# A change to a kernel

A Trainium2 kernel in raw Bass. Each change is traced through the code before it is run; then its result is given, and at the end why.

## The inputs

From the reference program:

~~~python
kernel_name = 'mk_metaformer_d2_conv_nhwc512_r4_a82363'
~~~

The reference program's inputs, by name, type and shape:

~~~text
x: float32 [16, 16, 16, 128]
L0_conv_Wq: float32 [128, 64]
L0_conv_bq: float32 [64]
L0_conv_Wk: float32 [128, 64]
L0_conv_bk: float32 [64]
L0_conv_Wv: float32 [128, 64]
L0_conv_bv: float32 [64]
L0_conv_Wr: float32 [64, 128]
L0_conv_br: float32 [128]
L0_ffn_Wg: float32 [128, 8]
L0_ffn_W1: float32 [8, 128, 512]
L0_ffn_b1: float32 [8, 512]
L0_ffn_W2: float32 [8, 512, 128]
L0_ffn_b2: float32 [8, 128]
L1_conv_kernel: float32 [3, 3, 16, 128]
L1_conv_bias: float32 [128]
L1_ffn_W1: float32 [512, 128]
L1_ffn_b1: float32 [512]
L1_ffn_W2: float32 [512, 512]
L1_ffn_b2: float32 [512]
L1_ffn_W3: float32 [128, 512]
L1_ffn_b3: float32 [128]
~~~

## The kernel

This version passes the check below. Parts that the changes do not touch are left out, as marked.

~~~python
from contextlib import ExitStack
import concourse.bass as bass
from concourse import mybir
F32 = mybir.dt.float32
F16 = mybir.dt.float16
BF16 = mybir.dt.bfloat16
ACT = mybir.ActivationFunctionType
ALU = mybir.AluOpType
AX = mybir.AxisListType
B, HW, C = 16, 16, 128
NPOS = HW * HW
TOK = B * NPOS
# ... lines 13 to 19 left out
MC = HID // 128
# ... lines 21 to 28 left out
SCALE_U = 2.0 ** 16
COEF = (DT / 2, DT, DT / 6)
COEF_OF = (0, 0, 1, 2)
# ... lines 32 to 47 left out
S_OUT = S_CONV + 2 * B
# ... lines 49 to 51 left out
OG = B // OGB
S_PLAIN = S_OUT + OG
# ... lines 54 to 56 left out
SPREAD, OFFSET, FULL_AT = 344, 0, 2 * B
# ... lines 58 to 63 left out
def build(nc, scores, x, wkq, wv, wr, bkq, bv, br, wg, w1, b1, w2, b2, ck, cb, r1, r2, r3, r3n, rb1, rb2, rb3, ident,
          iota, sel_e, out):
    ctx = ExitStack()
    with ctx:
        def sb(name, shape, dt=F32):
            return ctx.enter_context(nc.sbuf_tensor(name, shape, dt))
        def sem(name):
            return ctx.enter_context(nc.semaphore(name))
# ... lines 72 to 105 left out
        W1HL, W2HL = sb("W1HL", [128, 2 * NE * HID], F16), sb("W2HL", [128, 2 * NE * HID], F16)
# ... lines 107 to 112 left out
        G = sb("G", [128, 4096])
# ... lines 114 to 117 left out
        G16 = G[:, 0:2048].bitcast(F16).rearrange("p (h m n) -> p h m n", h=2, m=MC)
        GH, GL = G16[:, 0], G16[:, 1]
        GF = G[:, 2048:3072].rearrange("p (a n) -> p a n", a=2)
        TMP, SC = G[:, 3072:3584], G[:, 3584:4096]
# ... lines 122 to 126 left out
        NH = NHL[:, 0:TOK // 2].bitcast(F16)
        NL = NHL[:, TOK // 2:TOK].bitcast(F16)
# ... lines 129 to 131 left out
        NPF, NPH, NPL = (a.rearrange("p (y x) -> p y x", y=PAD) for a in
                         (G[:, 0:PADDED], G[:, PADDED:3 * PADDED // 2].bitcast(F16),
                          G[:, 3 * PADDED // 2:2 * PADDED].bitcast(F16)))
        CKH, CKL = sb("CKH", [128, TAPS * 128], F16), sb("CKL", [128, TAPS * 128], F16)
        PNH, PNL = sb("PNH", [128, PT], F16), sb("PNL", [128, PT], F16)
# ... lines 137 to 139 left out
        PGH = SQ[:, 0, :].bitcast(F16)[:, 0:2 * MC * PT].rearrange("p (a n) -> p a n", a=2)
        PGL = SQ[:, 1, :].bitcast(F16)[:, 0:2 * MC * PT].rearrange("p (a n) -> p a n", a=2)
        PACC = SD[:, 0, :].rearrange("p (e n) -> p e n", e=NE)
        PMO = sb("PMO", [128, PT])
        RH2, RL2 = sb("RH2", [128, MC, MC, 128], F16), sb("RL2", [128, MC, MC, 128], F16)
        RH3, RL3 = sb("RH3", [128, MC, 128], F16), sb("RL3", [128, MC, 128], F16)
        RHU = sb("RHU", [128, 3, MC, MC, 128], F16)
        RLU = sb("RLU", [128, 3, MC, MC, 128], F16)
        IDU, IDV = sb("IDU", [128, 128], BF16), sb("IDV", [128, 128], BF16)
# ... lines 149 to 151 left out
        CW = sb("CW", [128, MC, B])
        CI = sb("CI", [128, 4, MC, 2, B], F16)
        R1K = sb("R1K", [128, HID])
        UI = sb("UI", [128, MC, 2, B], F16)
        AI = sb("AI", [128, MC, 2, B], F16)
        UT = sb("UT", [128, MC, 2, B], F16)
        US = sb("US", [128, MC * B])
        VS = sb("VS", [128, MC * B])
        FS = sb("FS", [128, MC * B])
        Y = sb("Y", [128, B])
        YB = sb("YB", [128, B])
        UNSCALE = sb("UNSCALE", [128, B])
        HA, HB = sb("HA", [128, MC, 2, B], F16), sb("HB", [128, MC, 2, B], F16)
        HSS = sb("HSS", [128, MC, 2, B], F16)
        XIN = N[:, :].rearrange("p (t q c) -> p t q c", t=NT, q=QT)
        YS = N[:, :].rearrange("p (b s) -> p b s", b=B)
        PSUM = ctx.enter_context(nc.psum_tensor("PSUM", [128, 8, 512], F32))
        PS = [PSUM[:, i] for i in range(8)]
        PA, PB = PS[0:2], PS[2:4]
        SF = PS[4][:, 2 * MC * B:3 * MC * B]
        id_in, w_in, rk_in, mw_in, ck_in = (sem(k) for k in ("id_in", "w_in", "rk_in", "mw_in", "ck_in"))
        x_in = [sem(f"x_in{t}") for t in range(NT)]
        ck_zero, consts, w_hi, u_hi, w_lo = (sem(k) for k in ("ck_zero", "consts", "w_hi", "u_hi", "w_lo"))
        x_tr, x_c = sem("x_tr"), sem("x_c")
        ln_mean, ln_dev, ln_sq, ln_var, ln_log, ln_sd, ln_out = (
            sem("ln_" + k) for k in ("mean", "dev", "sq", "var", "log", "sd", "out"))
        at_pk, at_pv, at_kq, at_v, at_mk, at_mv, at_exp = (sem("at_" + k) for k in ("pk", "pv", "kq", "v", "mk", "mv", "exp"))
        at_tr, at_tk, at_prod, at_rp, at_gd, at_gds = (sem("at_" + k) for k in ("tr", "tk", "prod", "rp", "gd", "gds"))
        at_o, at_ot, at_y, at_x = (sem("at_" + k) for k in ("o", "ot", "y", "x"))
        g_l, g_v, g_e, g_ss, g_st, g_stc, g_sc = (sem("g_" + k) for k in ("l", "v", "e", "ss", "st", "stc", "sc"))
        pm_n, pm_s, pm_h, pm_g, pm_hi, pm_lo, pm_w, pm_e, pm_x, pm_ln, cv_p = (
            sem("pm_" + k) for k in ("n", "s", "h", "g", "hi", "lo", "w", "e", "x", "ln", "conv"))
        n_hi, n_lo, st_out, sc_in = (sem(k) for k in ("n_hi", "n_lo", "st_out", "sc_in"))
        mo_h, mo_hi, mo_f, mo_lo, mo_acc, mo_y, mo_x = (sem("mo_" + k) for k in ("h", "hi", "f", "lo", "acc", "y", "x"))
        b1e, b2e, b2s = sem("b1e"), sem("b2e"), sem("b2s")
        st_mean, st_dev, st_sq, st_var = (sem("st_" + k) for k in ("mean", "dev", "sq", "var"))
        cn_v, cn_s, cn_f, cn_h, cn_l, np_zero = (sem(k) for k in ("cn_v", "cn_s", "cn_f", "cn_h", "cn_l", "np_zero"))
        cv_p2, cv_y, cv_x = sem("cv_p2"), sem("cv_y"), sem("cv_x")
        rk_13, w13_out, rk_g0, rk_us = sem("rk_13"), sem("w13_out"), sem("rk_g0"), sem("rk_us")
        rk_p, rk_r, rk_hi, rk_f, rk_lo = (sem("rk_" + k) for k in ("p", "r", "hi", "f", "lo"))
        rk_u0, rk_ai, rk_uh, rk_u = (sem("rk_" + k) for k in ("u0", "ai", "uh", "u"))
        rk_s, rk_hs, rk_k, rk_yd, rk_y, rk_ys = (sem("rk_" + k) for k in ("s", "hs", "k", "yd", "y", "ys"))
        sp_p, sp_r, sp_hi, sp_f, sp_lo = ([sem(f"sp_{k}{g}") for g in range(3)] for k in ("p", "r", "hi", "f", "lo"))
        def split_count(s, j, lay):
            return 8 * (s - S_PLAIN) + 2 * j + lay
        SIXTEEN_AT = (0, SPREAD, TILE, 2 * TILE + 4 * B)
        COPY_STRIDE = (4 * B, 4 * B, 2 * B, 2 * B)
        def flat(lay):
            return PSUM[:, 5 * lay:5 * lay + 3].rearrange("p k n -> p (k n)")
        def repeated(lay, m, width, copies):
            return flat(lay)[:, bass.ds(SIXTEEN_AT[m], copies * COPY_STRIDE[m])].rearrange("p (w x) -> p w x", w=copies)[:, :, 0:width]
        def spread(lay, column):
            flat = PSUM[:, 5 * lay:5 * lay + 3].rearrange("p k n -> p (k n)")[:, column:column + MC * SPREAD]
# ... lines 205 to 210 stand in the diff
            return bass.ts(2 * i + par, TILE)
        SMALL = [(WKQ[:, :], wkq), (WV[:, :], wv), (WR[:, :], wr), (BKQ[:, :], bkq),
                 (BV[:, :], bv), (BR[:, :], br), (WG[:, :], wg), (B1[:, :], b1), (B2[:, :], b2),
                 (CB[:, :], cb), (IOTA[:, :], iota), (SELE[:, :, :], sel_e)]
        ODE = [(RB1[:, :], rb1), (RB2[:, :], rb2), (RB3[:, :], rb3), (R1K[:, :], r1), (R2F, r2), (R3F, r3), (R3N, r3n)]
        flat_w, quarters = "p e m n -> p (e m n)", "p (q n) -> p q n"
        def quarter(q):
            parts = [(W1H.rearrange(flat_w), W1L.rearrange(flat_w), W1F, SCALE_M),
                     (W2H.rearrange(flat_w), W2L.rearrange(flat_w), W2F, SCALE_M),
                     (RH2[:].rearrange(flat_w), RL2[:].rearrange(flat_w), R2F, SCALE_V),
                     (RH3[:].rearrange("p m n -> p (m n)"), RL3[:].rearrange("p m n -> p (m n)"), R3F, DT / 6 * SCALE_Y),
                     (CKH[:, :], CKL[:, :], CK[:, :, :].rearrange("p t n -> p (t n)"), SCALE_C)]
            return [(*(a.rearrange(quarters, q=4)[:, bass.ds(q, 1)] for a in p[:3]), p[3]) for p in parts]
        def fused_quarter(q):
            return [(*(a[:, c, bass.ds(q, 1)].rearrange("p k m n -> p k (m n)") for a in (RHU, RLU)),
                     W13F[:, bass.ds(q, 1)], SCALE_U * COEF[c]) for c in range(3)]
        SCRATCH = scores[:, :].rearrange("(t e) n -> e t n", e=NE)
        def corner(a):
            return a.rearrange("p (b y x) -> p b y x", b=B, y=HW)[:, :, 0:2, 0:2]
        def inside(a):
            return a[:, 1:HW + 1, 1:HW + 1]
        def corners(a):
            return a.rearrange("p (b y x) -> p b y x", b=B, y=2)
        def count(s, j, layer, h):
            return 16 * s + 4 * j + 2 * layer + h + 1
        def half_images(a, g, h):
            return a[:, bass.ts(g, OGB * NPOS)].rearrange("p (b h n) -> p b h n", b=OGB, h=2)[:, :, h]
        def half_rows(g, h):
            return out[bass.ts(g, OGB * NPOS), :].rearrange("(b h p) c -> p b h c", b=OGB, h=2)[:, :, h]
        FIRST_SUM = DD[:, 0:OGB * 128].rearrange("p (b n) -> p b n", b=OGB)
        def second_sum(g):
            return DD[:, bass.ts(g + 1, OGB * 128)].rearrange("p (b n) -> p b n", b=OGB)
        def out_blocks(g, h):
            return LV.rearrange("p (h n) -> p h n", h=2)[:, h, bass.ts(g, OGB * 128)]
        def moe_round(step, expert, i, late=True):
            def beside(slot):
                if late:
                    expert(i, slot + SLOTS)
                expert(i + 1, slot)
            for r in range(SPG):
                step(SPG * (i + 1) + 1 + r, False, beside, r)
        def moe_tail(step, expert):
            step(S_TAIL, False, lambda slot: expert(GROUPS - 1, slot + SLOTS))
        @block.sync
        def _(sp):
            sp.dma_start(ID[:, :], ident).then_inc(id_in, 16)
            for t in range(NT):
                sp.dma_start(XIN[:, t], x[t * TILE:(t + 1) * TILE, :].rearrange("(q p) c -> p q c", p=128)).then_inc(x_in[t], 16)
# ... lines 259 to 272 left out
            sp.dma_start(SC, scores[0:1, :].partition_broadcast(128)).then_inc(sc_in, 16)
            with sp.Fori(1, GROUPS) as g:
                sp.wait_ge(mo_y, PIECES * g)
                sp.dma_start(SC, scores[bass.ds(g, 1), :].partition_broadcast(128)).then_inc(sc_in, 16)
# ... lines 277 to 284 left out
        def _(gp):
            nc.gpsimd.memset(CK[:, :, :], 0.0).then_inc(ck_zero, 1)
            g = nc.gpsimd
            gp.wait_ge(rk_in, 16 * len(ODE))
            gp.wait_ge(mw_in, 32)
            gp.wait_ge(ck_in, 16 * 8)
# ... lines 291 to 294 left out
            gp.wait_ge(ln_out, 2 * NT)
            gp.wait_ge(w_lo, 4)
            gp.wait_ge(g_ss, 1)
            g.tensor_copy(NH, N[:, :]).then_inc(n_hi, 1)
            gp.wait_ge(n_hi, 1)
            for t in range(NT):
                r = g.tensor_tensor(NL[:, bass.ts(t, TILE)], N[:, bass.ts(t, TILE)], NH[:, bass.ts(t, TILE)], ALU.subtract)
            r.then_inc(n_lo, 1)
            gp.wait_ge(rk_y, 1)
            gp.wait_ge(n_lo, 1)
            nc.gpsimd.tensor_copy(YS[:, :, 0], Y[:, :]).then_inc(rk_ys, 1)
            def base_low(s):
                gp.wait_ge(rk_u, 4 * s + 3)
                g.tensor_tensor(AI[:, :, 1], VS[:, :].rearrange("p (m b) -> p m b", m=MC), AI[:, :, 0], ALU.subtract).then_inc(rk_ai, 1)
            def store(s):
                gp.wait_ge(rk_y, s + 1)
                g.tensor_tensor(YS[:, :, bass.ds(s, 1)], YB[:, :].unsqueeze(2), UNSCALE[:, :].unsqueeze(2), ALU.mult).then_inc(rk_ys, 1)
            def gelu_low(i, m):
                gp.wait_ge(mo_f, MC * i + m + 1)
                g.tensor_tensor(GL[:, m], GF[:, m % 2], GH[:, m], ALU.subtract).then_inc(mo_lo, 1)
            def add(i):
                gp.wait_ge(mo_y, PIECES * (i + 1))
                tok = bass.ts(i // NE if isinstance(i, int) else gp.snap(i // NE), TILE)
                g.tensor_tensor(X[:, tok], X[:, tok], TMP, ALU.add).then_inc(mo_x, 1)
            def moe_round(i, late=True):
                s = SPG * (i + 1) + 1
                gelu_low(i + 1, 0)
                base_low(s)
                if late:
                    add(i)
                gelu_low(i + 1, 1)
                store(s)
                gelu_low(i + 1, 2)
                gelu_low(i + 1, 3)
                base_low(s + 1)
                store(s + 1)
            base_low(0)
            moe_round(-1, False)
            with gp.Fori(0, GROUPS - 1) as i:
                moe_round(i)
            base_low(S_TAIL)
            add(GROUPS - 1)
            store(S_TAIL)
            g.memset(NPH, 0.0).then_inc(np_zero, 1)
            g.memset(NPL, 0.0).then_inc(np_zero, 1)
            with gp.Fori(S_STAT, S_CONV) as s:
                base_low(s)
                store(s)
            with gp.Fori(0, B) as t:
                gp.wait_ge(cn_h, t + 1)
                g.tensor_tensor(inside(NPL), inside(NPF), inside(NPH), ALU.subtract).then_inc(cn_l, 1)
                for r in range(2):
                    base_low(S_CONV + 2 * t + r)
                    store(S_CONV + 2 * t + r)
                gp.wait_ge(cv_y, t + 1)
                tok = bass.ts(t, NPOS)
                g.tensor_tensor(X[:, tok], X[:, tok], TMPC, ALU.add).then_inc(cv_x, 1)
            gp.wait_ge(cv_x, B)
            gp.wait_ge(rk_ys, S_CONV)
            with gp.Fori(0, OG) as i:
                g.tensor_tensor(FIRST_SUM, half_images(X, i, 0), half_images(N, i, 0), ALU.add).then_inc(o_s, 1)
# ... lines 356 to 362 stand in the diff
            g.tensor_tensor(YS[:, :, STEPS], YB[:, :], UNSCALE[:, :], ALU.mult).then_inc(rk_ys, 1)
        @block.tensor
        def _(pe):
            mm = nc.tensor.matmul
            def layer_norm(p, beside):
                def mean(t):
                    mm(PS[t][:, :], ONES[:, :], X[:, bass.ts(t, TILE)], start=True, stop=True).then_inc(ln_mean, 1)
                for t in range(NT // 2):
                    mean(t)
                for t in range(NT):
                    pe.wait_ge(ln_sq, NT * p + t + 1)
                    mm(PS[t][:, :], ONES[:, :], SQ4[:, t % 4], start=True, stop=True).then_inc(ln_var, 1)
                    if t < NT // 2:
                        mean(NT // 2 + t)
                    if t % 4 == 3:
                        beside(t // 4)
            pe.wait_ge(id_in, 16)
            for t in range(NT):
                pe.wait_ge(x_in[t], 16)
                if t >= 2:
                    pe.wait_ge(x_c, t - 1)
                for q in range(QT):
                    tr = nc.tensor.transpose(PA[t % 2][:, bass.ts(q, 128)], XIN[:, t, q], ID[:, :])
                tr.then_inc(x_tr, 1)
            pe.wait_ge(x_c, NT)
            pe.wait_ge(consts, 1)
            def fuse(half):
                if half == 0:
                    pe.wait_ge(rk_in, 16 * len(ODE))
                    pe.wait_ge(ln_log, NT // 2)
                    for k in range(MC):
                        t = mm(PS[k][:, :], R3N[:, bass.ts(k, 128)], R1K[:, :], start=True, stop=True)
                    t.then_inc(rk_13, 1)
            layer_norm(0, fuse)
            pe.wait_ge(w_in, 16 * len(SMALL))
            def project(i):
                for par in range(2):
                    mm(PS[4 + par][:, :], WKQ[:, :], N[:, tile(i, par)], start=True, stop=True).then_inc(at_pk, 1)
                for par in range(2):
                    mm(PS[6 + par][0:DIM, :], WV[:, :], N[:, tile(i, par)], start=True, stop=True).then_inc(at_pv, 1)
            def attention_round(i, nxt=True):
                for par in range(2):
                    pe.wait_ge(at_exp, 2 * i + par + 1)
                    for q in range(QT):
                        t = nc.tensor.transpose(PA[par][:, bass.ts(q, 128)], KQ[:, par, bass.ts(q, 128)], ID[:, :])
                    t.then_inc(at_tr, 1)
                if nxt:
                    project(i + 1)
# ... lines 411 to 489 left out
            for n in range(SUB):
                y, x_ = n // 2, n % 2
                t = mm(PA[1][:, 0:B], CK[:, 3 * (y + 1) + x_ + 1], corners(PMO[:, :])[:, :, y, x_],
# ... lines 493 to 542 left out
            def expert(g, slot):
# ... lines 544 to 550 left out
                for lay, m, k in PE_ORDER[slot] if slot < SLOTS else ():
# ... lines 552 to 569 left out
                    elif stop:
# ... lines 571 to 604 left out
            def step(s, first, beside=lambda slot: None, r=0):
                for j in range(4):
                    if j or not first:
                        pe.wait_ge(rk_s, 4 * s + j)
                    inject(1, IDV, CI[:, 3], True)
# ... lines 610 to 617 left out
                    if j < 3:
                        pe.wait_ge(rk_u, 4 * s + j + 1)
                        inject(0, IDU, CI[:, COEF_OF[j]], True)
                        inject(0, IDU, UI, False)
                    else:
                        pe.wait_ge(rk_ai, s + 2)
                        pe.wait_ge(rk_u, 4 * s + 4)
                        inject(0, IDU, AI, True)
                        inject(0, IDU, UT, False)
                    layer(s, j, 1, RHU[:, COEF_OF[j]], RLU[:, COEF_OF[j]], HB)
            pe.wait_ge(rk_ai, 1)
            for h in range(2):
                mm(PP[0][h][:, 0:W], IDU[:, :], AI[:, 2 * h:2 * h + 2], start=True, stop=True).then_inc(rk_p, 1)
# ... lines 631 to 647 left out
                q = slot - 2
                if 0 <= q < OGB:
                    if q == 0:
                        pe.wait_ge(o_s, i + 1)
                    r = nc.tensor.transpose(PS[5][:, bass.ts(q, 128)], FIRST_SUM[:, q], ID[:, :])
                    if q == OGB - 1:
                        r.then_inc(o_tr, 1)
                if slot == 7:
                    pe.wait_ge(o_c, i + 1)
            with pe.Fori(0, OG) as i:
                step(S_OUT + i, False, lambda slot, i=i: give(i, slot))
            def split_inject(lay, ident, what, start):
                copies = COPIES if start else 1
                rows = flat(lay)[:, 0:2 * SPREAD].rearrange("p (m x) -> p m x", m=2)[:, :, 0:copies * 4 * B]
                mm(rows.rearrange("p m (w x) -> p w m x", w=copies)[:, :, :, 0:B], ident[:, :],
                   what[:, 0:2, 0].unsqueeze(1).to_broadcast([128, copies, 2, B]), start=start, stop=False)
                mm(SPLIT_SUM[lay][:, 0:2], ident[:, :], what[:, 0:2, 1], start=False, stop=False)
                for m in (2, 3):
                    both = what[:, m].rearrange("p c b -> p (c b)").unsqueeze(1).to_broadcast([128, copies, 2 * B])
                    mm(repeated(lay, m, 2 * B, copies), ident[:, :], both, start=start, stop=False)
            def split_layer(s, j, lay, hi, lo, src, opening):
                waited = set()
                for i, (kind, k, m) in enumerate(SPLIT_ORDER):
                    low_half, group = kind in "lH", k // 2 if opening else SPLIT_OF[k]
                    if (low_half, group) not in waited:
                        waited.add((low_half, group))
                        if opening:
                            pe.wait_ge(rk_lo if low_half else rk_hi, count(s, j, lay, group))
                        else:
                            pe.wait_ge((sp_lo if low_half else sp_hi)[group], split_count(s, j, lay))
                    ends = all(SPLIT_OF[m] != SPLIT_OF[b] for _, _, b in SPLIT_ORDER[i + 1:])
                    if kind == "H":
                        out = PAIRED[1 - lay][m - 2]
                        t = mm(out, hi[:, k, m], src[:, k], start=False, stop=ends)
                    else:
                        copies = 1 if ends else COPIES
                        half = src[:, k, 1 if kind == "l" else 0].unsqueeze(1).to_broadcast([128, copies, B])
                        t = mm(repeated(1 - lay, m, B, copies), (lo if kind == "L" else hi)[:, k, m], half, start=False, stop=ends)
                    if ends:
                        t.then_inc(sp_p[SPLIT_OF[m]], 1)
            def split_step(s, opening):
                for j in range(4):
                    pe.wait_ge(rk_s, 4 * s + j)
                    split_inject(1, IDV, CI[:, 3], True)
                    split_layer(s, j, 0, RH2, RL2, HA, opening and j == 0)
                    if j == 1:
                        pe.wait_ge(rk_hs, s)
                        state_high()
                    if j == 2:
# ... lines 697 to 704 stand in the diff
                        split_inject(0, IDU, AI, True)
                        split_inject(0, IDU, UT, False)
                    split_layer(s, j, 1, RHU[:, COEF_OF[j]], RLU[:, COEF_OF[j]], HB, False)
            split_step(S_PLAIN, True)
            with pe.Fori(S_PLAIN + 1, STEPS) as s:
                split_step(s, False)
            pe.wait_ge(rk_hs, STEPS)
            state_high()
            state_low()
            for i in range(OG):
                pe.wait_ge(o_s, OG + i + 1)
                for q in range(OGB):
                    t = nc.tensor.transpose(PS[i][:, bass.ts(q, 128)], second_sum(i)[:, q], ID[:, :])
                t.then_inc(o_tr, 1)
        @block.scalar
        def _(act):
            A = nc.scalar.activation
            def layer_norm(p, eps):
                for i in range(NT // 4):
                    for k in range(4):
                        act.wait_ge(ln_dev, NT * p + 4 * i + k + 1)
                        A(SQ4[:, k], D4[:, k], ACT.Square).then_inc(ln_sq, 1)
                    for k in range(4):
                        act.wait_ge(ln_var, NT * p + 4 * i + k + 1)
                        A(SQ4[:, k], PS[4 * i + k][:, :], ACT.Ln, bias=EPS[:, eps:eps + 1]).then_inc(ln_log, 1)
                    for k in range(4):
                        act.wait_ge(ln_log, NT * p + 4 * i + k + 1)
                        A(SQ4[:, k], SQ4[:, k], ACT.Exp, scale=-0.5).then_inc(ln_sd, 1)
            nc.scalar.preload_act_table_set("natural_log_exp_and_others")
            with act.Fori(0, PAIRS) as i:
                for par in range(2):
                    act.wait_ge(x_tr, 2 * i + par + 1)
                    nc.scalar.copy(X[:, tile(i, par)], PA[par][:, :]).then_inc(x_c, 1)
            act.wait_ge(consts, 1)
            act.wait_ge(w_in, 16 * len(SMALL))
            layer_norm(0, 0)
            act.wait_ge(rk_13, 1)
            for k in range(MC):
                nc.scalar.copy(W13[k], PS[k][:, :]).then_inc(w13_out, 1)
            def copy_kq(i):
                for par in range(2):
                    act.wait_ge(at_pk, 2 * i + par + 1)
                    A(KQ[:, par], PS[4 + par][:, :], ACT.Identity, bias=BKQ[:, :]).then_inc(at_kq, 1)
            def copy_v(i):
                for par in range(2):
                    act.wait_ge(at_pv, 2 * i + par + 1)
                    A(V[:, par], PS[6 + par][0:DIM, :], ACT.Identity, bias=BV[:, :]).then_inc(at_v, 1)
            def exps(i):
# ... lines 753 to 844 left out
            def step(s, first, beside=lambda slot: None, r=0):
                for j in range(4):
                    for lay, hi, scale in ((0, HA, SCALE_U), (1, HB, SCALE_V)):
# ... lines 848 to 876 left out
            def split_step(s, opening):
                for j in range(4):
                    for lay, hi, scale in ((0, HA, SCALE_U), (1, HB, SCALE_V)):
                        if opening and j == 0 and lay == 0:
# ... lines 881 to 891 left out
            split_step(S_PLAIN, True)
            with act.Fori(S_PLAIN + 1, STEPS) as s:
# ... lines 894 to 898 left out
        def _(dve):
            v = nc.vector
            TT, TS, STT = v.tensor_tensor, v.tensor_scalar, v.scalar_tensor_tensor
            def layer_norm(p):
                for i in range(NT // 4):
                    for k in range(4):
                        dve.wait_ge(ln_mean, NT * p + 4 * i + k + 1)
                        TT(D4[:, k], X[:, bass.ts(4 * i + k, TILE)], PS[4 * i + k][:, :], ALU.subtract).then_inc(ln_dev, 1)
# ... lines 907 to 922 left out
            def attention_round(i, nxt=True):
                if nxt:
                    maxima(i + 1, 0)
                for par in range(2):
                    dve.wait_ge(at_rp, 2 * i + par + 1)
                    dve.wait_ge(at_gd, 2 * i + par + 1)
                    for b in range(IPT):
                        t = TS(GD[:, par, b, 0:DIM], PB[par][0:DIM, bass.ts(b, DIM)], RP[:, par, b:b + 1], None, ALU.mult)
                    t.then_inc(at_gds, 1)
                for hi, lo, src, scale in fused_quarter(i):
                    t = TS(hi, src, scale, None, ALU.mult)
# ... lines 934 to 942 left out
            def residual(i):
                for par in range(2):
                    dve.wait_ge(at_y, 2 * i + par + 1)
                    STT(X[:, tile(i, par)], PB[par][:, :], BR[:, :], X[:, tile(i, par)], ALU.add, ALU.add).then_inc(at_x, 1)
            def low_halves(i):
                dve.wait_ge(w_hi, i + 1)
                for hi, lo, src, scale in quarter(i):
                    STT(lo, src, scale, hi, ALU.mult, ALU.subtract)
                dve.wait_ge(u_hi, i + 1)
                for hi, lo, src, scale in fused_quarter(i):
                    t = STT(lo, src, scale, hi, ALU.mult, ALU.subtract)
# ... lines 954 to 973 left out
            def identities():
                dve.wait_ge(rk_us, 1)
                TS(IDU[:, :], ID[:, :], SCALE_U, None, ALU.mult)
                TS(IDV[:, :], ID[:, :], SCALE_V, None, ALU.mult)
                v.tensor_copy(B1E[:, :], B1[:, 0:MC]).then_inc(b1e, 1)
                TS(B2[:, :], B2[:, :], SCALE_M, None, ALU.mult)
                v.memset(UNSCALE[:, :], 1.0 / SCALE_Y)
                TS(RB3D[:, :], RB3[:, :], DT * SCALE_Y, None, ALU.mult).then_inc(b2s, 1)
                dve.wait_ge(b2s, 1)
                v.tensor_copy(B2E[:, :], B2[:, 0:1]).then_inc(b2e, 1)
            def constant(i):
                n = (0, 1, 3, 2)[i]
                src = (G0 if n < 3 else RB2)[:, :].unsqueeze(2).to_broadcast([128, MC, B])
                TS(CW[:, :, :], src, COEF[n] if n < 3 else 1.0, None, ALU.mult).then_inc(rk_us, 1)
                dve.wait_ge(rk_us, 2 + 3 * i)
                v.tensor_copy(CI[:, n, :, 0], CW[:, :, :]).then_inc(rk_us, 1)
                dve.wait_ge(rk_us, 3 + 3 * i)
                TT(CI[:, n, :, 1], CW[:, :, :], CI[:, n, :, 0], ALU.subtract).then_inc(rk_us, 1)
# ... lines 992 to 1004 left out
            link(TT(GA[:, :, :], LOGITS, wide(0), ALU.subtract))
            dve.wait_ge(g_e, 1)
            link(v.tensor_reduce(GR[:, 1], GP[:, :, :], AX.X, ALU.add))
# ... lines 1008 to 1011 left out
            link(STT(GA[:, :, :], GA[:, :, :], float(NE), IO, ALU.mult, ALU.add))
            link(v.tensor_reduce(GR[:, 3], GA[:, :, :], AX.X, ALU.min))
            link(TT(GO[:, :, :], IO, wide(3), ALU.is_equal))
            link(STT(GQ[:, :, :], GO[:, :, :], -2.0, GP[:, :, :], ALU.mult, ALU.add))
            link(v.tensor_reduce(GR[:, 4], GQ[:, :, :], AX.X, ALU.max))
            link(TT(GA[:, :, :], GQ[:, :, :], wide(4), ALU.is_lt))
            link(STT(GA[:, :, :], GA[:, :, :], float(NE), IO, ALU.mult, ALU.add))
            link(v.tensor_reduce(GR[:, 5], GA[:, :, :], AX.X, ALU.min))
            link(TT(GQ[:, :, :], IO, wide(5), ALU.is_equal))
            link(TT(GO[:, :, :], GO[:, :, :], GQ[:, :, :], ALU.add))
            link(STT(GR[:, 6], GR[:, 2], 1e-6, GR[:, 4], ALU.add, ALU.add))
            link(v.reciprocal(GR[:, 6], GR[:, 6]))
            link(TS(GR[:, 6], GR[:, 6], 1.0 / SCALE_M, None, ALU.mult))
# ... lines 1025 to 1028 left out
            TT(corners(PNL[:, :]), corner(N[:, :]), corners(PNH[:, :]), ALU.subtract).then_inc(pm_n, 1)
            identities()
            for e in range(NE):
# ... lines 1032 to 1036 left out
                TT(PGL[:, e % 2], PGF[:, e % 2], PGH[:, e % 2], ALU.subtract).then_inc(pm_lo, 1)
# ... lines 1038 to 1040 left out
            TT(PACC, PS[2][:, :].rearrange("p (e n) -> p e n", e=NE), B2[:, :].unsqueeze(2).to_broadcast([128, NE, PT]),
               ALU.add).then_inc(pm_e, 1)
# ... lines 1043 to 1046 left out
            v.tensor_reduce(PMO[:, :], PACC.rearrange("p e n -> p n e"), AX.X, ALU.add).then_inc(pm_e, 1)
            dve.wait_ge(pm_e, 3)
            TT(corners(XP[:, :]), corner(X[:, :]), corners(PMO[:, :]), ALU.add).then_inc(pm_x, 1)
            for n, (width, src, out) in enumerate(((PT, XP, PMO), (B, X1, Y))):
                dve.wait_ge(ln_mean, 2 * NT + n + 1)
                dve.wait_ge(pm_x, n + 1)
                TT(D[:, 0, 0:width], src[:, :], PA[0][:, 0:width], ALU.subtract).then_inc(ln_dev, 1)
                dve.wait_ge(ln_sd, 2 * NT + n + 1)
                TT(out[:, :], D[:, 0, 0:width], SD[:, 0, 0:width], ALU.mult).then_inc(pm_ln if n == 0 else rk_y, 1)
                if n == 0:
                    dve.wait_ge(cv_p, 1)
                    STT(X1[:, :], PA[1][:, 0:B], CB[:, :], corners(XP[:, :])[:, :, 0, 0], ALU.add, ALU.add).then_inc(pm_x, 1)
            dve.wait_ge(rk_y, 1)
            TS(YB[:, :], Y[:, :], SCALE_Y, None, ALU.mult)
            dve.wait_ge(rk_u0, 1)
            TT(US[:, :].rearrange("p (m b) -> p m b", m=MC), PS[3][:, 0:MC * B].rearrange("p (m b) -> p m b", m=MC),
               RB1[:, :].unsqueeze(2).to_broadcast([128, MC, B]), ALU.add).then_inc(rk_us, 1)
# ... lines 1064 to 1067 left out
            TT(AI[:, :, 1], US3, AI[:, :, 0], ALU.subtract).then_inc(rk_ai, 1)
            BOTH = PSUM[:, 0:2, SUM:SUM + 2 * B]
# ... lines 1070 to 1078 left out
            def expert(g, slot):
# ... lines 1080 to 1084 left out
                if 0 <= h < PIECES:
# ... lines 1086 to 1090 left out
                    STT(TMP[:, c], PS[7][:, c], B2E[:, :], SC[:, c], ALU.add, ALU.mult).then_inc(mo_y, 1)
# ... lines 1092 to 1095 left out
            def statistics(t, slot):
                if slot in (3, 4, 7, 9):
# ... lines 1098 to 1101 left out
                    r = TT(DD[:, tok], X[:, tok], PS[5][:, bass.ts(q, 128)], ALU.subtract)
# ... lines 1103 to 1115 left out
            def summed_low():
                TT(quad(HSS[:, :, 1]), quad(SF), quad(HSS[:, :, 0]), ALU.subtract).then_inc(rk_hs, 1)
            def state(s):
                dve.wait_ge(rk_k, s)
                dve.wait_ge(rk_ys, s)
                STT(YB[:, :], PS[4][:, 0:B], RB3D[:, :], YB[:, :], ALU.add, ALU.add).then_inc(rk_yd, 1)
            def state_end(s):
                dve.wait_ge(rk_yd, s)
                TT(YB[:, :], PS[4][:, B:2 * B], YB[:, :], ALU.add).then_inc(rk_y, 1)
            def step(s, first, beside=lambda slot: None, r=0, layers=range(8)):
                for j in range(4):
                    for lay, hi in ((0, HA), (1, HB)):
                        if 2 * j + lay not in layers:
                            continue
                        for h in range(2):
                            bank = PSUM[:, 2 * lay + h]
                            dve.wait_ge(rk_p, count(s, j, lay, h))
                            v.tensor_reduce(bank[:, SUM:SUM + 2 * B].rearrange("p (m b) -> p m b", m=2),
                                            bank[:, 0:4 * B].rearrange("p (m c b) -> p m b c", m=2, c=2),
                                            AX.X, ALU.add).then_inc(rk_r, 1)
# ... lines 1136 to 1138 left out
                        for h in range(2):
# ... lines 1140 to 1142 left out
                            TT(hi[:, sl, 1], full, hi[:, sl, 0], ALU.subtract).then_inc(rk_lo, 1)
                        if lay == 0:
                            if j == 0:
                                TS(quad(UI[:, :, 0]), quad(BOTH), 1.0 / SCALE_U, None, ALU.mult).then_inc(rk_uh, 1)
                                STT(two(VS[:, :]), BOTH, -1.0 / 3.0 / SCALE_U, two(CW[:, :, :].rearrange("p m b -> p (m b)")), ALU.mult, ALU.add)
                                dve.wait_ge(rk_uh, 2 * s + 1)
                                STT(quad(UI[:, :, 1]), quad(BOTH), 1.0 / SCALE_U, quad(UI[:, :, 0]), ALU.mult,
                                    ALU.subtract).then_inc(rk_u, 1)
                            elif j == 1:
                                dve.wait_ge(rk_u, 4 * s + 1)
                                STT(two(VS[:, :]), BOTH, 1.0 / 3.0 / SCALE_U, two(VS[:, :]), ALU.mult, ALU.add).then_inc(rk_u, 1)
                            elif j == 2:
                                dve.wait_ge(rk_u, 4 * s + 2)
                                STT(quad(AI[:, :, 0]), quad(BOTH), 2.0 / 3.0 / SCALE_U, quad(VS[:, :]), ALU.mult, ALU.add)
                                STT(two(VS[:, :]), BOTH, 2.0 / 3.0 / SCALE_U, two(VS[:, :]), ALU.mult, ALU.add).then_inc(rk_u, 1)
                            else:
                                TS(quad(UT[:, :, 0]), quad(BOTH), 1.0 / 3.0 / SCALE_U, None, ALU.mult).then_inc(rk_uh, 1)
                                dve.wait_ge(rk_uh, 2 * s + 2)
                                STT(quad(UT[:, :, 1]), quad(BOTH), 1.0 / 3.0 / SCALE_U, quad(UT[:, :, 0]), ALU.mult,
                                    ALU.subtract).then_inc(rk_u, 1)
                        else:
                            if j == 2 and not first:
                                state(s)
                            if j == 0:
                                v.tensor_copy(two(FS[:, :]), FULLB).then_inc(rk_s, 1)
                            elif j < 3:
                                dve.wait_ge(rk_s, 4 * s + j)
                                STT(two(FS[:, :]), FULLB, 2.0, two(FS[:, :]), ALU.mult, ALU.add).then_inc(rk_s, 1)
                            else:
                                dve.wait_ge(rk_s, 4 * s + 3)
                                TT(quad(HSS[:, :, 0]), quad(FULLB), quad(FS[:, :]), ALU.add)
                                TT(two(SF), FULLB, two(FS[:, :]), ALU.add).then_inc(rk_s, 1)
                            if j == 2 and not first:
                                state_end(s)
                        beside(8 * r + 2 * j + lay)
            step(0, True)
            def part(s, beside, begin, end):
                for r in range(2):
                    inside_step = range(max(begin - 8 * r, 0), min(end - 8 * r, 8))
                    if len(inside_step):
                        step(s + r, False, beside, r, inside_step)
            def rounds(start, count, beside):
                part(start, beside(0, True), 0, EDGE)
                with dve.Fori(0, count - 1) as i:
                    part(start + 2 * i, beside(i, False), EDGE, SLOTS)
                    part(start + 2 * (i + 1), beside(i + 1, False), 0, EDGE)
                part(start + 2 * (count - 1), beside(count - 1, False), EDGE, SLOTS)
            def experts_beside(g, opening):
                def beside(slot):
                    if slot < EDGE and not opening:
                        expert(g - 1, slot + SLOTS)
                    expert(g, slot)
                return beside
            rounds(1, GROUPS, experts_beside)
            moe_tail(step, expert)
            rounds(S_STAT, NT, lambda t, opening: lambda slot: statistics(t, slot))
# ... lines 1199 to 1204 stand in the diff
                for j in range(4):
                    for lay, hi in ((0, HA), (1, HB)):
                        old = opening and j == 0 and lay == 0
                        form, sums = (quad, quad(BOTH)) if old else (lambda a: a if len(a.shape) == 3 else rows(a), SPLIT_SUM[0])
                        full = SPLIT_FULL[lay]
                        if old:
                            for h in range(2):
                                bank = PSUM[:, h]
                                dve.wait_ge(rk_p, count(s, j, lay, h))
                                v.tensor_reduce(bank[:, SUM:SUM + 2 * B].rearrange("p (m b) -> p m b", m=2),
                                                bank[:, 0:4 * B].rearrange("p (m c b) -> p m b c", m=2, c=2),
                                                AX.X, ALU.add).then_inc(rk_r, 1)
                            for h in range(2):
                                dve.wait_ge(rk_f, count(s, j, lay, h))
                                sl = slice(2 * h, 2 * h + 2)
                                TT(hi[:, sl, 1], PSUM[:, h, FULL:FULL + 2 * B].rearrange("p (m b) -> p m b", m=2), hi[:, sl, 0],
                                   ALU.subtract).then_inc(rk_lo, 1)
                        else:
                            for g in (1, 2):
                                ms = SPLIT[g]
                                dve.wait_ge(sp_p[g], split_count(s, j, lay))
                                v.tensor_reduce(SPLIT_SUM[lay][:, ms[0]:ms[-1] + 1],
                                                PAIRED[lay][g - 1].rearrange("p (m c b) -> p m b c", m=len(ms), c=2),
                                                AX.X, ALU.add).then_inc(sp_r[g], 1)
                            for g, ms in enumerate(SPLIT):
                                dve.wait_ge(sp_f[g], split_count(s, j, lay))
                                sl = slice(ms[0], ms[-1] + 1)
                                TT(hi[:, sl, 1], full[:, sl], hi[:, sl, 0], ALU.subtract).then_inc(sp_lo[g], 1)
                        if lay == 0:
# ... lines 1234 to 1244 stand in the diff
                                STT(AI[:, :, 0], sums, 2 * third, rows(VS[:, :]), ALU.mult, ALU.add)
                                STT(rows(VS[:, :]), sums, 2 * third, rows(VS[:, :]), ALU.mult, ALU.add).then_inc(rk_u, 1)
                            else:
                                TS(UT[:, :, 0], sums, third, None, ALU.mult).then_inc(rk_uh, 1)
                                dve.wait_ge(rk_uh, 2 * s + 2)
                                STT(UT[:, :, 1], sums, third, UT[:, :, 0], ALU.mult, ALU.subtract).then_inc(rk_u, 1)
                        else:
                            if j == 2:
                                state(s)
                            if j == 0:
                                v.tensor_copy(rows(FS[:, :]), full).then_inc(rk_s, 1)
                                dve.wait_ge(rk_s, 4 * s)
                                summed_low()
                            elif j < 3:
                                dve.wait_ge(rk_s, 4 * s + j)
                                STT(rows(FS[:, :]), full, 2.0, rows(FS[:, :]), ALU.mult, ALU.add).then_inc(rk_s, 1)
                            else:
                                dve.wait_ge(rk_s, 4 * s + 3)
                                TT(HSS[:, :, 0], full, rows(FS[:, :]), ALU.add)
                                TT(rows(SF), full, rows(FS[:, :]), ALU.add).then_inc(rk_s, 1)
                            if j == 2:
                                state_end(s)
            split_step(S_PLAIN, True)
            with dve.Fori(0, (STEPS - S_PLAIN - 1) // 3) as n:
                for r in range(3):
                    split_step(S_PLAIN + 1 + 3 * n + r, False)
            dve.wait_ge(rk_s, 4 * STEPS)
            summed_low()
            state(STEPS)
            state_end(STEPS)
            dve.wait_ge(cv_x, B)
            dve.wait_ge(rk_ys, STEPS + 1)
            for i in range(OG):
                TT(second_sum(i), half_images(X, i, 1), half_images(N, i, 1), ALU.add).then_inc(o_s, 1)
def kernel(**inputs):
    import numpy as np
    import concourse.bacc as bacc
    from concourse.bass_utils import run_bass_kernel_spmd
    f = {k: np.asarray(a) for k, a in inputs.items()}
    t = np.ascontiguousarray
    sel_e = np.zeros((NE, NE, 128), np.float32)
    for e in range(NE):
        sel_e[e, e] = 1
    arrays = {
        "x": f["x"].reshape(TOK, C),
        "wkq": np.concatenate([f["L0_conv_Wk"], f["L0_conv_Wq"]], 1),
        "wv": f["L0_conv_Wv"], "wr": f["L0_conv_Wr"],
        "bkq": np.concatenate([f["L0_conv_bk"], f["L0_conv_bq"]])[:, None],
        "bv": f["L0_conv_bv"][:, None], "br": f["L0_conv_br"][:, None],
        "wg": f["L0_ffn_Wg"],
        "w1": f["L0_ffn_W1"].transpose(1, 0, 2).reshape(C, NE * HID),
        "b1": f["L0_ffn_b1"].reshape(NE * MC, 128).T,
        "w2": f["L0_ffn_W2"].reshape(NE * MC, 128, C).transpose(1, 0, 2).reshape(128, NE * MC * C),
        "b2": f["L0_ffn_b2"].T,
        "ck": f["L1_conv_kernel"].reshape(TAPS, 16, 128), "cb": f["L1_conv_bias"][:, None],
# ... lines 1300 to 1318 left out
~~~

## The check

Each version is built for the chip and then run in the instruction-level simulator with its race detector on. The run must end, and the outputs must be finite and agree with the reference within bounds. A version can fail by a data race, a semaphore race, a deadlock, NaN or inf, wrong values, a read of memory that it has not written, or a refusal by the build. The simulator fills memory that was never written with NaN and refuses most reads of bytes that still belong to an earlier tile. The race detector takes semaphore waits and drains, with what follows from them, as order. Queue order serves between TensorE's matmuls and transposes, except in the row-tile case below; on another engine it does not order a compute instruction's write after an earlier compute instruction's read, whatever the distance. It also counts as data races, when nothing orders them, two engines on one PSUM bank and 32-partition quadrant, reads included; two matmuls from different row tiles of one tiling mode into one bank and quadrant; and two Pool instructions in which different Q7 cores both read or both write the same 16 partitions, the cores being counted from each operand's start partition. A wait on an engine's compute instruction covers its earlier compute instructions. Most reads of SBUF or PSUM bytes last written under another tensor's name are refused, padding included.

## Change 1, to the kernel above

~~~diff
--- before.py
+++ after.py
@@ -205,6 +205,9 @@
             return flat.rearrange("p (m x) -> p m x", m=MC)[:, :, 0:B]
         SPLIT_SUM, SPLIT_FULL = (tuple(spread(lay, OFFSET + c) for lay in range(2)) for c in (0, FULL_AT))
         PAIRED = tuple((PS[5 * lay + 1][:, 0:2 * B], PS[5 * lay + 2][:, 4 * B:6 * B]) for lay in range(2))
+        C0, C0_TWO_THIRDS, XA, XB, XT, ZERO = (SC[:, bass.ts(n, MC * B)] for n in range(6))
+        IA, IB = (SC[:, bass.ts(6 + n, MC * B)].bitcast(F16).rearrange("p (m c b) -> p m c b", m=MC, c=2) for n in range(2))
+        x_const, x_ah, x_al, x_t, x_b, x_bh, x_bl, x_v = (sem("x_" + k) for k in ("const", "ah", "al", "t", "b", "bh", "bl", "v"))
         o_s, o_tr, o_c, o_out = (sem("o_" + k) for k in ("s", "tr", "c", "out"))
         block = ctx.enter_context(nc.Block())
         def tile(i, par):
@@ -356,7 +359,28 @@
                 base_low(S_OUT + i)
                 store(S_OUT + i)
                 gp.wait_ge(o_tr, i + 1)
+            def form(a):
+                return a.rearrange("p (m b) -> p m b", m=MC)
+            g.memset(ZERO, 0.0)
+            g.tensor_scalar(C0, CW[:, :, :].rearrange("p m b -> p (m b)"), 3.0, None, ALU.mult)
+            g.tensor_scalar(C0_TWO_THIRDS, CW[:, :, :].rearrange("p m b -> p (m b)"), 2.0, None, ALU.mult).then_inc(x_const, 1)
+            gp.wait_ge(x_const, 1)
+            def bases(s):
+                n = s - S_PLAIN + 1
+                gp.wait_ge(rk_u, 4 * s + 1)
+                g.tensor_tensor(XB, XA, C0, ALU.add).then_inc(x_b, 1)
+                g.tensor_scalar(XT, XA, -1.0 / 3.0, None, ALU.mult).then_inc(x_t, 1)
+                g.tensor_tensor(IA[:, :, 0], form(XA), form(ZERO), ALU.add).then_inc(x_ah, 1)
+                gp.wait_ge(x_t, n)
+                g.tensor_tensor(VS[:, :], XT, C0_TWO_THIRDS, ALU.add).then_inc(x_v, 1)
+                gp.wait_ge(x_ah, n)
+                g.tensor_tensor(IA[:, :, 1], form(XA), IA[:, :, 0], ALU.subtract).then_inc(x_al, 1)
+                gp.wait_ge(x_b, n)
+                g.tensor_tensor(IB[:, :, 0], form(XB), form(ZERO), ALU.add).then_inc(x_bh, 1)
+                gp.wait_ge(x_bh, n)
+                g.tensor_tensor(IB[:, :, 1], form(XB), IB[:, :, 0], ALU.subtract).then_inc(x_bl, 1)
             with gp.Fori(S_PLAIN, STEPS) as s:
+                bases(s)
                 base_low(s)
                 store(s)
             gp.wait_ge(rk_y, STEPS + 1)
@@ -697,8 +721,12 @@
                         state_low()
                     if j < 3:
                         pe.wait_ge(rk_u, 4 * s + j + 1)
-                        split_inject(0, IDU, CI[:, COEF_OF[j]], True)
+                    if j == 0:
+                        split_inject(0, IDU, CI[:, 0], True)
                         split_inject(0, IDU, UI, False)
+                    elif j < 3:
+                        pe.wait_ge(x_al if j == 1 else x_bl, s - S_PLAIN + 1)
+                        split_inject(0, IDU, IA if j == 1 else IB, True)
                     else:
                         pe.wait_ge(rk_ai, s + 2)
                         pe.wait_ge(rk_u, 4 * s + 4)
@@ -1199,6 +1227,7 @@
             rounds(S_CONV, B, lambda t, opening: lambda slot: conv(t, slot))
             with dve.Fori(S_OUT, S_PLAIN) as s:
                 step(s, False)
+            dve.wait_ge(x_const, 1)
             def split_step(s, opening):
                 def rows(a):
                     return a.rearrange("p (m b) -> p m b", m=MC)
@@ -1234,11 +1263,11 @@
                             third = 1.0 / 3.0 / SCALE_U
                             if j == 0:
                                 TS(form(UI[:, :, 0]), sums, 1.0 / SCALE_U, None, ALU.mult).then_inc(rk_uh, 1)
-                                STT(form(VS[:, :]), sums, -third, form(CW[:, :, :].rearrange("p m b -> p (m b)")), ALU.mult, ALU.add)
+                                STT(form(XA), sums, 1.0 / SCALE_U, form(C0), ALU.mult, ALU.add)
                                 dve.wait_ge(rk_uh, 2 * s + 1)
                                 STT(form(UI[:, :, 1]), sums, 1.0 / SCALE_U, form(UI[:, :, 0]), ALU.mult, ALU.subtract).then_inc(rk_u, 1)
                             elif j == 1:
-                                dve.wait_ge(rk_u, 4 * s + 1)
+                                dve.wait_ge(x_v, s - S_PLAIN + 1)
                                 STT(rows(VS[:, :]), sums, third, rows(VS[:, :]), ALU.mult, ALU.add).then_inc(rk_u, 1)
                             elif j == 2:
                                 dve.wait_ge(rk_u, 4 * s + 2)
~~~

### Trace

1. Hunks in order.
   - Hunk 1: eight views of SC (C0, C0_TWO_THIRDS, XA, XB, XT, ZERO, IA, IB) and eight semaphores x_const, x_ah, x_al, x_t, x_b, x_bh, x_bl, x_v.
   - Hunk 2: Pool fills ZERO, C0 and C0_TWO_THIRDS, then runs `bases(s)` ahead of `base_low(s)` in the split loop, writing XB, XT, IA, IB and VS.
   - Hunk 3: TensorE injects IA at j=1 and IB at j=2 in place of CI plus UI (PSUM banks 0 to 2).
   - Hunk 4: VectorE waits x_const once before the split steps.
   - Hunk 5: VectorE writes XA at j=0 instead of VS, and at j=1 waits x_v instead of rk_u.

2. Shapes. MC*B = 4*16 = 64, and SC is `G[:, 3584:4096]`, 512 words. Six fp32 views take 0..383, IA takes 384..447 and IB 448..511. Each of the last two gives 128 fp16 = 4*2*16. The sum is exactly 512 and no SBUF is added.

3. Semaphore space. Listing the printed declarations gives about 127 with NT = 8; eight more make about 135, below the 256 per core that the Trainium skill states in its quick reference. The new names do not repeat x_tr, x_c or x_in0..7. Each new semaphore has one incrementing engine, so no wait can be met by a foreign increment.

4. Is SC still in use when Pool writes it? The last reader is `STT(TMP[:, c], ..., SC[:, c], ...).then_inc(mo_y, 1)`. Pool has waited `mo_y >= PIECES * GROUPS` in `add(GROUPS - 1)`. The DMA writes of SC precede those reads. VectorE writes XA only after x_const, so it is ordered behind its own old reads too. NPF, NPH and NPL end at 2*324 = 648 of G. The definitions of LV, DD and TMPC are left out. LV and DD as wide as G would hit NPH, which Pool zeroes before the statistics; TMPC is finished by `gp.wait_ge(cv_x, B)`. No printed access meets G[3584:4096] later.

5. Constants. `constant(i)` takes n in the order 0, 1, 3, 2, so CW ends as G0*DT/6. Then C0 = 3*CW = DT/2*G0, and C0_TWO_THIRDS = 2*CW = DT/3*G0, two thirds of C0. No printed later line writes CW. ZERO has no increment, but the wait on x_const covers the earlier memset; `gp.wait_ge(x_const, 1)` stands before the first read.

6. Arithmetic. With u = sums/SCALE_U, XA = u + DT/2*G0. At j=1 the old inject was CI[COEF_OF[1]] = CI[0] plus UI, the same quantity. At j=2 it was CI[1] = DT*G0 plus UI; XB = XA + C0 = u + DT*G0. The old VS was -u/3 + DT/6*G0; the new one is -u/3 - DT/6*G0 + DT/3*G0 = -u/3 + DT/6*G0. All three agree apart from fp32 rounding. The fp16 split into high and remainder has the form already used for UI.

7. Chain inside `bases(s)`, n = s - S_PLAIN + 1.
   - First trip, n = 1: Pool waits rk_u >= 4*S_PLAIN+1, carried by the STT of UI low. XA's STT is earlier on VectorE, so it is covered.
   - XB, XT and IA high read only XA, C0 and ZERO.
   - VS reads XT after `x_t >= n`; IA low reads IA high after `x_ah >= n`; IB high reads XB after `x_b >= n`; IB low follows `x_bh >= n`.
   
   The Trainium skill warns, in the GPSIMD reference, that consecutive Pool instructions are no barrier between cores. Here each read after a write has a wait, and all operands start at partition 0.

8. Could the next trip overwrite XA early? XA is read last by the IA low instruction, after x_v, so VectorE's own x_v wait is not enough. TensorE waits `x_al >= n` at j=1, and VectorE's later waits on sp_p follow TensorE's work after that. XA's write at s+1 is therefore ordered behind all reads.

9. Pool's own reuse. XT is read by the VS instruction, which VectorE awaits through x_v at j=1. XB's last read is IB low, awaited by TensorE at j=2 through x_bl. Pool's writes at n+1 wait rk_u = 4(s+1)+1, reached only after both. For IA and IB, TensorE's reads at j=1 and j=2 precede sp_p increments that VectorE has waited for by then. The middle and last trips have the same shape.

10. VS crosses engines now. Does the Pool write race the read in `base_low(s-1)`? That read increments rk_ai to s+1; TensorE waits `rk_ai >= s+1` at j=3 of step s-1, before the work that opens step s. The plain step before S_PLAIN has the same wait. VectorE's VS write at j=2 of s-1 carries rk_u 4(s-1)+3. Each predecessor is ordered. VectorE at j=1 reads VS after x_v >= n; then rk_u 4s+2 guards j=2 and rk_u 4s+3 guards `base_low`.

11. The removed wait `rk_u >= 4*s+1`: Pool itself waited for that value before issuing VS, so x_v implies it. The rk_u counts stay one per j. UI is read only at j=0, after `rk_u >= 4*s+1`.

12. PSUM. At j=1 and j=2 TensorE still waits rk_u 4s+j+1, which comes after VectorE has read `sums`. So `split_inject(..., True)` does not meet that read in the bank. At j=0 the XA read of `sums` precedes the counted STT. A single inject still has `start=True` in each of the three banks, at columns 0 and 344, at 512 and at 1088. Its low part then uses `start=False`, so accumulation begins correctly.

13. Operand forms. In the opening case `form` is quad, which already takes a flat 64-column AP such as FS[:, :]. Otherwise `rows` makes C0 and XA [128,4,16]. IA as [p,4,2,16] accepts `what[:, 0:2, 0]` and `what[:, m]`. All Pool operands are in SBUF; `tensor_scalar` on Pool is not shown in the printed kernel, and the Trainium skill does not list a prohibition.

14. Deadlock? VectorE waits x_const after step S_PLAIN-1. Pool reaches it after `o_tr >= OG`, which TensorE gives inside that last plain step, and after store(S_PLAIN-1), whose rk_y comes from VectorE at j=2 of the same step. In the loop, Pool runs bases(s) on j=0's rk_u, then base_low on j=2's, then store on rk_y = s+1 from j=2's `state_end`. None needs a later VectorE act. state(s) needs rk_ys = s from store(s-1), finished before bases(s). No cycle forms.

15. Weighing. No fault was followed to a failure. The riskiest new access is Pool's write of VS together with XA's rewrite; TensorE's waits on rk_ai and `x_al` close them. What remains uncertain is a left-out user of SC and the acceptance of Pool's scalar form. The forecast is that the version passes.

Verdict before the run: it passes the check (chance of passing: 87 in 100).

### Result

The version passed the check. It also gave the right result on a Trainium2 chip.

## Why change 1 passed

A near version failed with a semaphore race:

~~~text
SemaphoreRace: Pool (I-396) increments semaphore 201:rk_u from 732 to 733 and is not ordered after PE (I-5575)'s wait for it >= 732, which can be met by DVE (I-9895) (incremented it to 732) and also by this update: on hardware the wait may pass after either.
~~~

From that version to this one (the hunks that bear on the fault; 4 others are left out):

~~~diff
--- before.py
+++ after.py
@@ -368,14 +368,14 @@
             def bases(s):
                 n = s - S_PLAIN + 1
-                gp.wait_ge(x_a, n)
-                g.tensor_copy(IA[:, :, 0], form(XA)).then_inc(x_ah, 1)
+                gp.wait_ge(rk_u, 4 * s + 1)
+                g.tensor_tensor(XB, XA, C0, ALU.add).then_inc(x_b, 1)
                 g.tensor_scalar(XT, XA, -1.0 / 3.0, None, ALU.mult).then_inc(x_t, 1)
-                g.tensor_tensor(XB, XA, C0, ALU.add).then_inc(x_b, 1)
+                g.tensor_tensor(IA[:, :, 0], form(XA), form(ZERO), ALU.add).then_inc(x_ah, 1)
+                gp.wait_ge(x_t, n)
+                g.tensor_tensor(VS[:, :], XT, C0_TWO_THIRDS, ALU.add).then_inc(x_v, 1)
                 gp.wait_ge(x_ah, n)
                 g.tensor_tensor(IA[:, :, 1], form(XA), IA[:, :, 0], ALU.subtract).then_inc(x_al, 1)
-                gp.wait_ge(x_t, n)
-                g.tensor_tensor(VS[:, :], XT, C0_TWO_THIRDS, ALU.add).then_inc(rk_u, 1)
                 gp.wait_ge(x_b, n)
-                g.tensor_copy(IB[:, :, 0], form(XB)).then_inc(x_bh, 1)
+                g.tensor_tensor(IB[:, :, 0], form(XB), form(ZERO), ALU.add).then_inc(x_bh, 1)
                 gp.wait_ge(x_bh, n)
                 g.tensor_tensor(IB[:, :, 1], form(XB), IB[:, :, 0], ALU.subtract).then_inc(x_bl, 1)
@@ -1261,8 +1263,10 @@
                             third = 1.0 / 3.0 / SCALE_U
                             if j == 0:
-                                if opening:
-                                    STT(form(XA), sums, 1.0 / SCALE_U, form(C0), ALU.mult, ALU.add).then_inc(x_a, 1)
+                                TS(form(UI[:, :, 0]), sums, 1.0 / SCALE_U, None, ALU.mult).then_inc(rk_uh, 1)
+                                STT(form(XA), sums, 1.0 / SCALE_U, form(C0), ALU.mult, ALU.add)
+                                dve.wait_ge(rk_uh, 2 * s + 1)
+                                STT(form(UI[:, :, 1]), sums, 1.0 / SCALE_U, form(UI[:, :, 0]), ALU.mult, ALU.subtract).then_inc(rk_u, 1)
                             elif j == 1:
-                                dve.wait_ge(rk_u, 4 * s + 1)
+                                dve.wait_ge(x_v, s - S_PLAIN + 1)
                                 STT(rows(VS[:, :]), sums, third, rows(VS[:, :]), ALU.mult, ALU.add).then_inc(rk_u, 1)
                             elif j == 2:
@@ -1272,7 +1276,5 @@
                             else:
                                 TS(UT[:, :, 0], sums, third, None, ALU.mult).then_inc(rk_uh, 1)
-                                dve.wait_ge(x_v, s - S_PLAIN + 1)
-                                STT(rows(XA), sums, third, rows(VSC), ALU.mult, ALU.add).then_inc(x_a, 1)
-                                dve.wait_ge(rk_uh, s - S_PLAIN + 1 + 2 * S_PLAIN)
+                                dve.wait_ge(rk_uh, 2 * s + 2)
                                 STT(UT[:, :, 1], sums, third, UT[:, :, 0], ALU.mult, ALU.subtract).then_inc(rk_u, 1)
                         else:
~~~

The easiest place to break is `rk_u`, the counter that TensorE, Pool and VectorE all wait on. In this version Pool's VS write signals `.then_inc(x_v, 1)`, and every `rk_u` increment in the split step comes from VectorE, one per j. `bases(s)` opens with `gp.wait_ge(rk_u, 4 * s + 1)`, so it starts only after VectorE's j=0 work for that same step.

The near version let Pool's VS write do `.then_inc(rk_u, 1)`. VectorE prepared XA for the next step at j=3 with `.then_inc(x_a, 1)`, before its own UT-low increment. Since 732 = 4·182+4 and 733 = 4·183+1, the wait is likely TensorE's `pe.wait_ge(rk_u, 4 * s + 4)` at s=182. Pool's increment is likely the one for s=183, released by that early `x_a`. Nothing ordered it after VectorE's increment to 732 or after TensorE's wait, so either update could satisfy the wait. The message states this rule.

Moving VS off the shared counter needs its own protection. VectorE's `dve.wait_ge(x_v, s - S_PLAIN + 1)` orders Pool's VS write before the read at j=1. TensorE's `x_al` and `x_bl` waits, followed by VectorE's `sp_p` waits, order the Pool reads of XA and XB before the next step.

The trace in hindsight. The forecast was right. Steps 3, 8, 10 and 11 carry it: each new semaphore is incremented by Pool alone, XA and VS reuse is ordered, and `rk_u` stays at one increment per j. Step 11 does not name the engine behind those increments, which is the point the near version's failure turns on. Recounted: 127 semaphores plus 8 is 135, SC fills exactly 512 words, and `base_low(s-1)` brings `rk_ai` to s+1. Step 4 rested partly on the left-out LV, DD and TMPC definitions; step 13 left open whether Pool's `g.tensor_scalar` is accepted. The simulator pass settles the build and the ordering; the separate chip run gave the right result.

To carry over. When part of a counted chain moves to another engine, check whether that engine would increment a semaphore the old engine still counts, and whether the new increment can run before the old engine's previous one. If it can, a separate semaphore with its own wait removes that ambiguity.
